# A change to a kernel

A Trainium2 kernel in raw Bass. Each change is traced through the code before it is run; then its result is given, and at the end why.

## The inputs

The reference program's inputs, by name, type and shape:

~~~text
L0_attn_x: float32 [16, 256, 128]
L0_attn_W_qkv: float32 [384, 128]
L0_attn_W_out: float32 [128, 128]
L0_ffn_centroids: float32 [16, 128]
L0_ffn_expert_biases: float32 [16]
L0_ffn_Wr: float32 [16, 128, 128]
L0_ffn_br: float32 [16, 128]
L0_ffn_Ws: float32 [2, 128, 128]
L0_ffn_bs: float32 [2, 128]
L1_attn_ln_gamma: float32 [128]
L1_attn_ln_beta: float32 [128]
L1_attn_w_qkv: float32 [128, 3072]
L1_attn_w_out: float32 [1024, 128]
L1_ffn_w1_w: float32 [512, 128]
L1_ffn_w1_s: float32 [512]
L1_ffn_w2_w: float32 [512, 128]
L1_ffn_w2_s: float32 [512]
L1_ffn_h1_w: float32 [512, 512]
L1_ffn_h1_s: float32 [512]
L1_ffn_h2_w: float32 [512, 512]
L1_ffn_h2_s: float32 [512]
L1_ffn_w3_w: float32 [128, 512]
L1_ffn_w3_s: float32 [128]
~~~

## The kernel

This version passes the check below. Parts that the changes do not touch are left out, as marked.

~~~python
import concourse.bass as bass
from concourse import mybir
from contextlib import ExitStack
def block_kernel(nc, x, w, const, out):
    F32 = mybir.dt.float32
    F32R = mybir.dt.float32r
    U32 = mybir.dt.uint32
    ALU = mybir.AluOpType
    ACT = mybir.ActivationFunctionType
    AX = mybir.AxisListType
    P = 128
    SEQS, LEN, E = x.shape
# ... lines 13 to 28 left out
    CHUNKS = 4
# ... lines 30 to 32 left out
    with ctx:
# ... lines 34 to 154 left out
        bank = [ctx.enter_context(nc.psum_tensor(f"bank{b}", [P, BLK], F32)) for b in range(8)]
# ... lines 156 to 186 left out
        def i_is(i, *ns):
            return isinstance(i, int) and i in ns
# ... lines 189 to 478 left out
        z_chain, z_stats, z_ve, z_rstd, z_xn, z_tp, z_xnT = (
            sem(n) for n in ("z_chain", "z_stats", "z_ve", "z_rstd", "z_xn", "z_tp", "z_xnT"))
# ... lines 481 to 490 left out
        EARLY_CHUNKS = 2
        FIRST_TURNS = 2 * CHUNKS - EARLY_CHUNKS
        def first_normed(c, k):
            if c < EARLY_CHUNKS:
                return zxn[:, c, k, :]
            return xg[:, 2 * (c - EARLY_CHUNKS) + k // 4, k % 4 * P:(k % 4 + 1) * P]
        def first_apply_vector(dve, c):
            dve.wait_ge(z_rstd, c + 1)
            for k in range(CHUNK):
                ins = nc.vector.tensor_scalar(first_normed(c, k), X[:, c * CHUNK + k, :],
                                              zmv[:, c % 2, k, 0:1], zrstd[:, c % 2, k:k + 1],
                                              ALU.subtract, ALU.mult)
            ins.then_inc(z_xn, 1)
# ... lines 504 to 516 left out
        def first_turn_scalar(act, c):
# ... lines 518 to 520 left out
            ins.then_inc(z_xnT, 1)
        def late_turn_tensor(pe, c, half):
            pe.wait_ge(z_xn, c + 1)
            pe.wait_ge(z_xnT, EARLY_CHUNKS + 2 * (c - EARLY_CHUNKS) + half)
            for k in range(4 * half, 4 * half + 4):
                ins = nc.tensor.transpose(Y[:, k % 4 * P:(k % 4 + 1) * P], first_normed(c, k), ident[:, :])
            ins.then_inc(z_tp, 1)
        def late_turn_scalar(act, c, half):
            act.wait_ge(z_tp, EARLY_CHUNKS + 2 * (c - EARLY_CHUNKS) + half + 1)
            nc.scalar.activation(XnT[:, (2 * c + half) * BLK:(2 * c + half + 1) * BLK], Y[:, :], ACT.Copy)\
                .then_inc(z_xnT, 1)
# ... lines 532 to 1024 left out
        def _(sp):
# ... lines 1026 to 1038 left out
            for c in range(EARLY_CHUNKS, CHUNKS):
# ... lines 1040 to 1064 left out
        def _(pool):
# ... lines 1066 to 1068 left out
            for c in range(EARLY_CHUNKS):
                first_rstd_pool(pool, c)
            pool.wait_ge(z_xnT, 1)
            pool_xT(pool, LA, 0, 0)
            pool_xT(pool, LA, 1, 1)
            first_rstd_pool(pool, EARLY_CHUNKS)
            def la_step(i, p):
# ... lines 1076 to 1078 left out
                if i_is(i, 0):
                    first_rstd_pool(pool, EARLY_CHUNKS + 1)
                if i_is(i, 2):
                    pool.wait_ge(z_xnT, FIRST_TURNS)
# ... lines 1083 to 1131 left out
                if kind == "v":
                    continue
                sa_rope_pool(pool, 0, 0, a, kind)
                if (a, kind) in SA_FIRST_ROUNDS:
                    norm_pool(pool, 2, SEQS - 1, SA_FIRST_ROUNDS.index((a, kind)))
            def sa_step(i, p):
                more = not (i_is(i, SEQS - 1))
                for a in range(QUADS):
                    two = behind(i, 2)
                    if a == 0 and two is not None:
                        rstd_pool(pool, 3, two, 0)
                    if a == 1 and two is not None:
                        residual_pool(pool, 3, two)
                    if a == 2 and two is not None:
                        rstd_pool(pool, 3, two, 1)
                    if a == SA_INPUT_SLOT and not i_is(i, SEQS - 2, SEQS - 1):
                        sa_input_pool(pool, i + 2, p)
                    if i_is(i, SEQS - 1):
                        if a == 0:
                            pool.wait_ge(s_w[FFN], 16 * 7)
                            pool.wait_ge(c_junit, SEQS * UNITS_S)
                            pool.wait_ge(c_exp, QUAD * QUADS * (SEQS - 1))
                        ffn_weights_pool(pool, WEIGHT_SLOTS[a][:1])
                    sa_norm_pool(pool, i, a, 0)
                    if i_is(i, SEQS - 1):
                        ffn_weights_pool(pool, WEIGHT_SLOTS[a][1:])
                    if more:
                        sa_rope_pool(pool, i + 1, 1 - p, a, "q")
                    if more:
                        sa_rope_pool(pool, i + 1, 1 - p, a, "k")
            over_sequences(pool, sa_step, 4)
            for i in (SEQS - 2, SEQS - 1):
                for k in range(ROUNDS[3]):
                    norm_pool(pool, 3, i, k)
            def ffn_step(i, p):
                if not (i_is(i, 0)):
                    norm_pool(pool, 4, i - 1, 0)
            over_sequences(pool, ffn_step)
            norm_pool(pool, 4, SEQS - 1, 0)
        @block.vector
        def _(dve):
            chains = [Chain(dve, v_chain[r], n) for r, n in enumerate(
                (norm_marks(0), norm_marks(1), norm_marks(2), norm_marks(3), norm_marks(4)))]
            def run_piece(r, pieces, k, i, p):
                ch = chains[r]
                if k == 0:
                    ch.begin(i)
                ch.i = i
                pieces[k](i, p)
                if k == len(pieces) - 1:
                    ch.end()
            nc.vector.memset(va.rearrange("p a t c -> p (a t c)"), 0.0).then_inc(s_va, 1)
            nc.vector.memset(state.rearrange("p h c -> p (h c)"), 0.0).then_inc(s_va, 1)
            dve.wait_ge(s_va, 2)
            nc.vector.memset(va.rearrange("p a t (h c) -> p (a t h) c", c=HW)[:, :, LA_D:VA], 1.0).then_inc(s_va, 1)
            for c in range(EARLY_CHUNKS):
                first_stats_vector(dve, c)
            for c in range(EARLY_CHUNKS):
                first_apply_vector(dve, c)
            first_stats_vector(dve, EARLY_CHUNKS)
            dve.wait_ge(s_const, 16 * 7)
            for part in range(2):
                la_feat_vector(dve, 0, 0, part)
            n1 = norm_vector(dve, 1, chains[1], lambda p: Yt)
            def la_step(i, p):
                more, live = not i_is(i, SEQS - 1, SEQS), not i_is(i, SEQS)
                if not i_is(i, 0):
                    la_state_vector(dve, i - 1)
                if more:
                    la_feat_vector(dve, i + 1, 1 - p, 0)
                if not i_is(i, 0):
                    la_divide_vector(dve, i - 1, 0)
                if i_is(i, 0):
                    first_apply_vector(dve, EARLY_CHUNKS)
                if not i_is(i, 0, 1, 2):
                    run_piece(1, n1, 3, i - LA_TURN_LAG, 1 - p)
                if live:
                    for g in range(1, LA_GROUPS):
                        la_mask_vector(dve, i, 0, g)
                if more:
# ... lines 1212 to 1217 stand in the diff
                    la_divide_vector(dve, i - 1, 1)
                if not i_is(i, 0, 1):
                    run_piece(1, n1, 1, i - LA_LAG, p)
                if live:
                    for g in range(1, LA_GROUPS):
# ... lines 1223 to 1230 stand in the diff
                if i_is(i, 3):
                    dve.wait_ge(s_wsh, 1)
                    dve.wait_ge(s_ident, 16)
                    nc.vector.scalar_tensor_tensor(Wsh[:, :], Wsh[:, :], 0.5, ident[:, :], ALU.mult, ALU.add)\
                        .then_inc(s_wsh, 1)
            over_sequences(dve, la_step, 4)
            rch = Chain(dve, b_rch, MOE_ROUTER_MARKS)
            rch.begin(0)
            dve.wait_ge(s_gp, 2)
            for part in range(MOE_EXP_PART):
                moe_router_vector(dve, rch, 0, 0, part)
            la_state_vector(dve, SEQS - 1)
            la_divide_vector(dve, SEQS - 1, 0)
            run_piece(1, n1, 3, SEQS - 3, 1)
            for part in range(MOE_EXP_PART, MOE_ROUTER_PARTS):
                moe_router_vector(dve, rch, 0, 0, part)
            rch.end()
            run_piece(1, n1, 0, SEQS - 2, 0)
            la_divide_vector(dve, SEQS - 1, 1)
            run_piece(1, n1, 1, SEQS - 2, 0)
            moe_low_vector(dve, 0, 0)
            moe_scaled_vector(dve, 0, 0)
            moe_scaled_vector(dve, 0, 1)
            run_piece(1, n1, 2, SEQS - 2, 0)
            moe_scaled_vector(dve, 0, 2)
            run_piece(1, n1, 3, SEQS - 2, 0)
            rch.begin(1)
            for part in range(MOE_EXP_PART):
                moe_router_vector(dve, rch, 1, 1, part)
            n2 = norm_vector(dve, 2, chains[2], moe_y, XPAIRS, fine=True)
            def moe_step(i, p):
                for what, part in MOE_ORDER:
                    if what == "norm":
                        if not i_is(i, 0):
                            if i_is(i, 1) and part == len(n2) - 1:
                                dve.wait_ge(n_tp[1], SEQS)
                            run_piece(2, n2, part, i - 1, 1 - p)
                        elif part in MOE_LAST_NORM:
                            run_piece(1, n1, MOE_LAST_NORM.index(part), SEQS - 1, 1)
                    if what == "early" and not i_is(i, SEQS - 2, SEQS - 1):
                        if part == 0:
                            rch.begin(i + 2)
                        rch.i = i + 2
                        moe_router_vector(dve, rch, i + 2, p, part)
                    if what == "late" and not i_is(i, SEQS - 1):
                        rch.i = i + 1
                        moe_router_vector(dve, rch, i + 1, 1 - p, part)
                    if what == "pair":
                        moe_scaled_vector(dve, i, part)
                    if what == "low" and not i_is(i, SEQS - 1):
                        moe_low_vector(dve, i + 1, 1 - p)
                    if what == "next" and not i_is(i, SEQS - 1):
                        moe_scaled_vector(dve, i + 1, part)
            over_sequences(dve, moe_step)
            for a, kind in FIRST_UNITS:
                if kind == "v":
                    continue
                for part in range(2):
                    sa_rope_vector(dve, 0, a, kind, first_bank(a, kind), part)
                if (a, kind) in SA_FIRST_PIECES:
                    k = SA_FIRST_PIECES.index((a, kind))
                    for piece in ((k // 2 * 3, k // 2 * 3 + 1) if k % 2 == 0 else (k // 2 * 3 + 2,)):
                        run_piece(2, n2, piece, SEQS - 1, 1)
            ffn_row_vector(dve)
            ffn_ternary_vector(dve)
            n3 = norm_vector(dve, 3, chains[3], lambda p: ysb, T)
            def sa_step(i, p):
                for a in range(QUADS):
                    last = before(i, p, a)
                    more = not i_is(i, SEQS - 1)
                    for j in range(2):
                        sa_max_vector(dve, i, a, j)
                    if last:
                        for j in range(2, 4):
                            sa_turn_vector(dve, last[0], last[2], j)
                    for j in range(2, 4):
                        sa_max_vector(dve, i, a, j)
                    sa_rec_vector(dve, i, a, 0)
                    if more:
                        for part in range(2):
                            sa_rope_vector(dve, i + 1, a, "q", UB_["q"], part)
                    sa_rec_vector(dve, i, a, 1)
                    if more:
                        for part in range(2):
                            sa_rope_vector(dve, i + 1, a, "k", UB_["k"], part)
                    else:
                        if a == QUADS - 1:
                            ffn_input_vector(dve, 0)
                        ffn_weights_vector(dve, WEIGHT_SLOTS[a])
                    k, back = SA_PIECES[a]
                    of = behind(i, back)
                    if of is not None:
                        run_piece(3, n3, k, of, p if back == 2 else 1 - p)
            over_sequences(dve, sa_step, 4)
            for j in range(2, 4):
                sa_turn_vector(dve, SEQS - 1, QUADS - 1, j)
            nc.vector.tensor_scalar(s1h[:, :], fs[:, 0, :], 0.5, None, ALU.mult).then_inc(s_fs, 1)
            dve.wait_ge(s_fs, 1)
            nc.vector.tensor_tensor(s12[:, :], s1h[:, :], fs[:, 1, :], ALU.mult).then_inc(s_fs, 1)
            dve.wait_ge(s_fs, 2)
            run_piece(3, n3, 1, SEQS - 2, 0)
            ffn_in_vector(dve, 0)
            for k in range(2, len(n3)):
                run_piece(3, n3, k, SEQS - 2, 0)
            for k in range(2):
                run_piece(3, n3, k, SEQS - 1, 1)
            n4 = norm_vector(dve, 4, chains[4], lambda p: yf[:, p, :, :])
            def ffn_step(i, p):
                more, behind = not i_is(i, SEQS - 1), not i_is(i, 0)
                if i_is(i, 0):
                    ffn_input_vector(dve, 1)
                for m in range(2):
                    dve.wait_ge(d_a1, 2 * i + m + 1)
                    if m == 0:
                        dve.wait_ge(d_m2, reached(2 * i))
                    ffn_split_vector(dve, i, m, f1, f1S, d_fhi, d_fs)
                if i_is(i, 0):
                    for k in range(2, len(n3)):
                        run_piece(3, n3, k, SEQS - 1, 1)
                if more:
                    ffn_in_vector(dve, i + 1)
                if behind:
                    ffn_out_vector(dve, i - 1, 1 - p)
                    run_piece(4, n4, 0, i - 1, 1 - p)
                if not i_is(i, SEQS - 2, SEQS - 1):
                    ffn_input_vector(dve, i + 2)
                if behind:
                    run_piece(4, n4, 1, i - 1, 1 - p)
            over_sequences(dve, ffn_step)
            ffn_out_vector(dve, SEQS - 1, 1)
            for k in range(len(n4)):
                run_piece(4, n4, k, SEQS - 1, 1)
        @block.scalar
        def _(act):
            for c in range(EARLY_CHUNKS):
                first_turn_scalar(act, c)
            act.wait_ge(s_va, 3)
            la_exp_scalar(act, 0)
            la_v_scalar(act, 0, 0)
            la_blocks_scalar(act, 0, 0)
            def la_step(i, p):
                more, live = not i_is(i, SEQS - 1, SEQS), not i_is(i, SEQS)
                if more:
                    la_exp_scalar(act, i + 1)
                if live:
                    la_mask_scalar(act, i, 0)
                if more:
# ... lines 1378 to 1385 stand in the diff
                    la_blocks_scalar(act, i + 1, 1 - p)
                if live:
# ... lines 1388 to 1398 stand in the diff
            moe_router_scalar(act, 0, 0)
            la_sums_scalar(act, SEQS - 1, 1)
            norm_scalar(act, 1, SEQS - 3, TB[:, 0:LEN])
            moe_gates_scalar(act, 0, 0)
            la_turn_scalar(act, SEQS - 1)
            norm_scalar(act, 1, SEQS - 2, TB[:, 0:LEN])
            act.wait_ge(s_w[SA], 16 * 4)
            moe_far_scalar(act, 0, FAR)
            moe_router_scalar(act, 1, 1)
            def moe_step(i, p):
                more = not i_is(i, SEQS - 1, SEQS)
                if not i_is(i, 0, 1):
                    norm_scalar(act, 2, i - 2)
                if i_is(i, 1):
                    norm_scalar(act, 1, SEQS - 1)
                if more:
                    moe_gates_scalar(act, i + 1, 1 - p)
                if not i_is(i, SEQS):
                    moe_far_scalar(act, i, 4 + FAR)
                if not i_is(i, SEQS - 2, SEQS - 1, SEQS):
                    moe_router_scalar(act, i + 2, p)
                if more:
                    moe_far_scalar(act, i + 1, FAR)
                if i_is(i, 0, 1, 2):
                    ffn_excess_scalar(act, SEQS - 3 + i, 1 - p)
            over_sequences(act, moe_step, 4)
            moe_step(SEQS, 0)
            for a in range(QUADS):
                sa_v_scalar(act, 0, 0, a, first_bank(a, "v"))
            norm_scalar(act, 2, SEQS - 1)
            def sa_step(i, p):
                for a in range(QUADS):
                    last = before(i, p, a)
                    for j in range(QUAD):
                        sa_exp_scalar(act, i, a, j)
                        if j == 1 and not i_is(i, SEQS - 1):
                            sa_v_scalar(act, i + 1, 1 - p, a, UB_["v"])
                    sa_norm_scalar(act, i, a, 1)
                    if a == SA_NT_SLOT and behind(i, 2) is not None:
                        norm_scalar(act, 3, i - 2, out_bank(i)[:, 0:LEN])
                    for j in range(2, 4):
                        sa_norm_scalar(act, i, a, j)
                    if a in SA_Y_SLOTS and not i_is(i, 0):
                        sa_out_scalar(act, i - 1, SA_Y_SLOTS.index(a), out_bank(i))
                    for j in range(2):
                        sa_turn_scalar(act, i, a, j)
                    if last:
                        sa_pv_scalar(act, *last)
            over_sequences(act, sa_step, 4)
            act.wait_ge(s_fs, 2)
            ffn_in_scalar(act, 0)
            sa_pv_scalar(act, SEQS - 1, 1, QUADS - 1)
            act.wait_ge(c_y, T * SEQS)
            for t in range(T):
                sa_out_scalar(act, SEQS - 1, t, VB[:, t * E:(t + 1) * E])
            def gelu(i, product, dst, written, done):
                for m in range(2):
                    act.wait_ge(written, 2 * i + m + 1)
                    for k in range(2):
                        ob = 2 * m + k
                        ins = nc.scalar.activation(dst[:, ob, :], HB[m][:, k * LEN:(k + 1) * LEN], ACT.Gelu,
                                                   scale=fs[:, 2 + product, ob:ob + 1])
                    ins.then_inc(done, 1)
            def ffn_step(i, p):
                act.wait_ge(d_fs, reached(2 * i))
                gelu(i, 0, f1, d_m1, d_a1)
                if i_is(i, 0):
                    norm_scalar(act, 3, SEQS - 2)
                if not (i_is(i, SEQS - 1)):
                    ffn_in_scalar(act, i + 1)
                if i_is(i, 0):
                    norm_scalar(act, 3, SEQS - 1)
                act.wait_ge(d_y, reached(i))
                gelu(i, 1, f2, d_m2, d_a2)
            over_sequences(act, ffn_step)
        @block.tensor
        def _(pe):
            pe.wait_ge(s_ident, 16)
            for c in range(EARLY_CHUNKS):
                first_turn_tensor(pe, c)
            pe.wait_ge(s_w[LA], 32)
            la_qk_tensor(pe, 0, 0)
            la_v_tensor(pe, 0, 0)
            la_qk_tensor(pe, 1, 1)
            pe.wait_ge(z_xnT, EARLY_CHUNKS)
            def la_step(i, p):
                more, live = not i_is(i, SEQS - 1, SEQS), not i_is(i, SEQS)
                if live:
                    la_scores_tensor(pe, i, p, 0)
                if more:
                    la_v_tensor(pe, i + 1, 1 - p)
                if not i_is(i, 0):
                    la_sums_tensor(pe, i - 1, 1 - p, 1)
                if not i_is(i, 0, 1):
                    la_out_tensor(pe, i - 2)
                if not i_is(i, 0, 1, 2):
# ... lines 1495 to 1502 stand in the diff
                    la_scores_tensor(pe, i, p, 1)
                if i_is(i, SEQS - 1):
                    pe.wait_ge(s_w[MOE], 16 * 4)
                    pe.wait_ge(a_feat, SEQS)
                    moe_router_tensor(pe, 0, 0)
# ... lines 1508 to 1520 stand in the diff
            over_sequences(pe, la_step, 4)
            la_sums_tensor(pe, SEQS - 1, 1, 1)
            pe.wait_ge(a_state, SEQS)
            norm_tensor(pe, 1, SEQS - 3, TB)
            la_out_tensor(pe, SEQS - 2)
            la_back_tensor(pe, SEQS - 1, 1)
            moe_gates_tensor(pe, 0, 0)
            pe.wait_ge(n_xnT[1], SEQS - 2)
            la_turn_tensor(pe, SEQS - 1)
            pe.wait_ge(s_wsh, 2)
            pe.wait_ge(s_sel, 1)
            pe.wait_ge(s_brlo, 1)
            for k in range(FAR):
                moe_spread_tensor(pe, 0, 0, k)
            la_out_tensor(pe, SEQS - 1)
            norm_tensor(pe, 1, SEQS - 2, TB)
            pe.wait_ge(n_xnT[1], SEQS - 1)
            moe_spread_tensor(pe, 0, 0, FAR)
            moe_router_tensor(pe, 1, 1)
            def moe_step(i, p):
                more = not i_is(i, SEQS - 1)
                moe_shared_tensor(pe, i, p)
                for k in range(XPAIRS):
                    moe_pair_tensor(pe, i, p, k)
                    if k < 4:
                        moe_spread_tensor(pe, i, p, k + 4)
                    elif more:
                        moe_spread_tensor(pe, i + 1, 1 - p, k - 4)
                    if k == 0 and i_is(i, 1):
                        norm_tensor(pe, 1, SEQS - 1)
                    if k == 0 and not i_is(i, 0, 1):
                        if i_is(i, 2):
                            pe.wait_ge(n_xnT[1], SEQS)
                        norm_tensor(pe, 2, i - 2)
                    if k == 2 and more:
                        moe_gates_tensor(pe, i + 1, 1 - p)
                    if k == 4 and not i_is(i, SEQS - 2, SEQS - 1):
                        moe_router_tensor(pe, i + 2, p)
            over_sequences(pe, moe_step, 4)
            norm_tensor(pe, 2, SEQS - 2)
            pe.wait_ge(c_w, BLOCKS)
            for a, kind in FIRST_UNITS:
                sa_first_wait(pe, a, kind)
                for p in range(2):
                    if first_bank(a, kind) is YB_M[p]:
                        pe.wait_ge(n_yn[2], SEQS - 1 + p)
                sa_unit_tensor(pe, 0, 0, a, kind, first_bank(a, kind))
            norm_tensor(pe, 2, SEQS - 1)
            pe.wait_ge(c_jv, ROPES)
            pe.wait_ge(c_js, VS)
            pe.wait_ge(n_xnT[2], SEQS)
            ffn_count_tensor(pe)
            def sa_step(i, p):
                for a in range(QUADS):
                    n = i * QUADS + a
                    last = before(i, p, a)
                    more = not i_is(i, SEQS - 1)
                    if more or a == 0:
                        sa_scores_tensor(pe, i, p, a)
                    if last:
                        sa_turn_tensor(pe, last[0], last[2], 2)
                        if not more and a - 1 in SA_Y_SLOTS:
                            pe.wait_ge(y_ready[SA], T * (i - 1) + SA_Y_SLOTS.index(a - 1) + 1)
                        sa_turn_tensor(pe, last[0], last[2], 3)
                    if i_is(i, 0) and a == 0:
                        pe.wait_ge(d_ternary, 1)
                    if more:
                        pe.wait_ge(c_pta, reached(2 * n))
                        sa_unit_tensor(pe, i + 1, 1 - p, a, "v", UB_["v"])
                    if last:
                        sa_pv_tensor(pe, *last, 0)
                    if more:
                        pe.wait_ge(c_ptv, reached(2 * (n - 1) + 1))
                        sa_unit_tensor(pe, i + 1, 1 - p, a, "q", UB_["q"])
                        pe.wait_ge(c_ptv, reached(2 * (n - 1) + 2))
                        sa_unit_tensor(pe, i + 1, 1 - p, a, "k", UB_["k"])
                    if last:
                        sa_pv_tensor(pe, *last, 1)
                    if a in SA_Y_SLOTS and not i_is(i, 0):
                        if more:
# ... lines 1601 to 1721 left out
~~~

## The check

Each version is built for the chip and then run in the instruction-level simulator with its race detector on. The run must end, and the outputs must be finite and agree with the reference within bounds. A version can fail by a data race, a semaphore race, a deadlock, NaN or inf, wrong values, a read of memory that it has not written, or a refusal by the build. The simulator fills memory that was never written with NaN and refuses most reads of bytes that still belong to an earlier tile. The race detector takes semaphore waits and drains, with what follows from them, as order. Queue order serves between TensorE's matmuls and transposes, except in the row-tile case below; on another engine it does not order a compute instruction's write after an earlier compute instruction's read, whatever the distance. It also counts as data races, when nothing orders them, two engines on one PSUM bank and 32-partition quadrant, reads included; two matmuls from different row tiles of one tiling mode into one bank and quadrant; and two Pool instructions in which different Q7 cores both read or both write the same 16 partitions, the cores being counted from each operand's start partition. A wait on an engine's compute instruction covers its earlier compute instructions. Most reads of SBUF or PSUM bytes last written under another tensor's name are refused, padding included.

## Change 1, to the kernel above

~~~diff
--- before.py
+++ after.py
@@ -1212,6 +1212,8 @@
                     la_feat_vector(dve, i + 1, 1 - p, 1)
                 if i_is(i, 0):
                     first_stats_vector(dve, EARLY_CHUNKS + 1)
+                if i_is(i, 1):
+                    first_apply_vector(dve, EARLY_CHUNKS + 1)
                 if not i_is(i, 0, 1):
                     run_piece(1, n1, 0, i - LA_LAG, p)
                 if not i_is(i, 0):
@@ -1223,8 +1225,6 @@
                         la_mask_vector(dve, i, 1, g)
                 if not i_is(i, 0, 1):
                     run_piece(1, n1, 2, i - LA_LAG, p)
-                if i_is(i, 0):
-                    first_apply_vector(dve, EARLY_CHUNKS + 1)
                 if i_is(i, 2):
                     dve.wait_ge(s_w[MOE], 16 * 4)
                     nc.vector.tensor_tensor(Wsh[:, :], WsT[:, 0, :], WsT[:, 1, :], ALU.add).then_inc(s_wsh, 1)
@@ -1378,8 +1378,8 @@
                     la_v_scalar(act, i + 1, 1 - p)
                 if not i_is(i, 0):
                     la_sums_scalar(act, i - 1, 1)
-                if i_is(i, 0, 1):
-                    late_turn_scalar(act, EARLY_CHUNKS + i, 0)
+                if i_is(i, 0):
+                    late_turn_scalar(act, EARLY_CHUNKS, 0)
                 if not i_is(i, 0, 1, 2):
                     norm_scalar(act, 1, i - LA_TURN_LAG, TB[:, 0:LEN])
                 if more:
@@ -1388,11 +1388,15 @@
                     la_mask_scalar(act, i, 1)
                 if not i_is(i, 0):
                     la_turn_scalar(act, i - 1)
-                if i_is(i, 0, 1):
-                    late_turn_scalar(act, EARLY_CHUNKS + i, 1)
+                if i_is(i, 0):
+                    late_turn_scalar(act, EARLY_CHUNKS, 1)
+                if i_is(i, 1):
+                    late_turn_scalar(act, EARLY_CHUNKS + 1, 0)
                 if live:
                     la_ktok_scalar(act, i)
                     la_sums_scalar(act, i, 0)
+                if i_is(i, 1):
+                    late_turn_scalar(act, EARLY_CHUNKS + 1, 1)
                 if not i_is(i, 0, 1, 2):
                     ffn_excess_scalar(act, i - LA_LAG - 1, 1 - p)
             over_sequences(act, la_step, 4)
@@ -1495,8 +1499,8 @@
                     pe.wait_ge(a_va, at_most_all(i + 2))
                     pe.wait_ge(a_state, i)
                     norm_tensor(pe, 1, i - LA_TURN_LAG, TB)
-                if i_is(i, 0, 1):
-                    late_turn_tensor(pe, EARLY_CHUNKS + i, 0)
+                if i_is(i, 0):
+                    late_turn_tensor(pe, EARLY_CHUNKS, 0)
                 if not i_is(i, 0):
                     la_back_tensor(pe, i - 1, 1)
                 if live:
@@ -1508,13 +1512,17 @@
                 if not i_is(i, 0):
                     pe.wait_ge(n_xnT[1], reached(i - LA_TURN_LAG + 1))
                     la_turn_tensor(pe, i - 1)
-                if i_is(i, 0, 1):
-                    late_turn_tensor(pe, EARLY_CHUNKS + i, 1)
+                if i_is(i, 0):
+                    late_turn_tensor(pe, EARLY_CHUNKS, 1)
+                if i_is(i, 1):
+                    late_turn_tensor(pe, EARLY_CHUNKS + 1, 0)
                 if live:
                     la_sums_tensor(pe, i, p, 0)
                     la_ktok_tensor(pe, i, p)
                 if not i_is(i, SEQS - 2, SEQS - 1, SEQS):
                     la_qk_tensor(pe, i + 2, p)
+                if i_is(i, 1):
+                    late_turn_tensor(pe, EARLY_CHUNKS + 1, 1)
                 if live:
                     la_state_tensor(pe, i, p)
                     la_back_tensor(pe, i, 0)
~~~

### Trace

1. Hunks in order.
- Vector, two hunks: `first_apply_vector(dve, EARLY_CHUNKS + 1)`, chunk 3, moves from late step 0 to step 1, after `la_feat_vector(.., 1)`. It touches X, `zmv`, `zrstd`, `xg`, `z_rstd` and `z_xn`.
- Scalar, first hunk: the early slot keeps only chunk 2 half 0.
- Scalar, second hunk: chunk 2 half 1 stays in place. Chunk 3 half 0 goes after `la_turn_scalar(act, 0)`, and half 1 after `la_sums_scalar(act, 1, 0)`. These touch bank Y, XnT, `z_tp` and `z_xnT`.
- Tensor, two hunks: the same split. Chunk 3 half 0 follows `la_turn_tensor(pe, 0)`; half 1 follows `la_qk_tensor(pe, 3, 1)` and precedes `la_state_tensor(pe, 1, 1)`. These touch Y, `xg`, `z_xn`, `z_xnT` and `z_tp`.

2. Counts. `FIRST_TURNS = 2 * CHUNKS - EARLY_CHUNKS` is 6.
- `z_xnT` receives 1 and 2 from the early turns, 3 and 4 from chunk 2 in step 0, and 5 and 6 from chunk 3 in step 1.
- Tensor chunk 3 half 0 waits `z_xn` >= 4 and `z_xnT` >= 4; half 1 waits `z_xnT` >= 5.
- Scalar half 0 waits `z_tp` >= 2+2+0+1 = 5, and half 1 waits 6.
Each engine still issues the halves in the same order, so every wait threshold has one meaning. No semaphore race appears in these lines.

3. Does the moved apply have its inputs?
- `dve.wait_ge(z_rstd, c + 1)` is 4. Pool runs `first_rstd_pool(pool, EARLY_CHUNKS + 1)` in its step 0, after the statistics that Vector writes in step 0, which stay there.
- `zmv[:, c % 2]` is slot 1, written for chunk 3 in step 0. No further chunk uses that slot.
- The destination `xg[:, 2 * (c - EARLY_CHUNKS) + k // 4, ...]` is rows 2 and 3, while chunk 2 has rows 0 and 1, so the two chunks do not overlap.
- The operands are those of the old call, two per-partition scalars with a tensor input.
The inputs are ready and the call is legal.

4. Can the new positions deadlock?
- Vector in step 1: state 0, feat of sequence 2, divide(0, 0), mask(1, 0), feat part 1, apply(3), then divide(0, 1).
- Tensor in step 1: scores(1, 0), v(2), sums(0, 1), back(0, 1), scores(1, 1), turn(0), late(3, 0), sums(1, 0), ktok(1), qk(3), late(3, 1), state, back.
- The apply needs Pool and earlier Vector work. Late(3, 0) needs the apply, which Vector issues before divide(0, 1).
- Scalar in step 1: turn(0), late(3, 0), ktok(1), sums(1, 0), late(3, 1). Tensor issues the matching products in the order turn, late, sums, ktok, qk, late. Late(3, 1) on Tensor needs `z_xnT` = 5, signalled by Scalar's late(3, 0), which needs only Tensor's late(3, 0).
No cycle shows in the printed order.

5. Does anyone read chunk 3 of XnT too early? `HB[m][:, k * LEN:(k + 1) * LEN]` with k up to 1, in a bank of `BLK` columns, suggests LEN = 256. A chunk of 1024 tokens is then four sequences, and chunk 3 holds sequences 12 to 15. Pool executes `pool.wait_ge(z_xnT, FIRST_TURNS)` at step 2, which covers all six turns before its later copies. `la_qk_tensor(pe, 3, 1)` in step 1 concerns chunk 0. The data are available in time.

6. Bank Y between the two late halves: the half 1 transpose overwrites columns that Scalar read for half 0. `pe.wait_ge(z_xnT, 5)` comes from that Scalar activation's completion, so this pair is ordered. The transposes between late(2, 1) and late(3, 0) are ordered by `z_xnT` >= 4.

7. Who uses Y next after late(3, 1)? Scalar's activation reads `Y[:, :]` and signals `z_xnT` = 6. The norm of stage 1 is built with `lambda p: Yt`, a name that points to the same bank, although its definition is left out. The block's output product, `la_out_tensor(pe, i - 2)`, is then the writer, first at step 2 with sequence 0. Tensor's path to it after late(3, 1) is state(1), back(1, 0), scores(2, 0), v(3), sums(1, 1), then la_out(0). Which wait on that path implies `z_xnT` = 6?

8. Before the change, Scalar read Y for half 1 ahead of `la_ktok_scalar(act, 1)` and `la_sums_scalar(act, 1, 0)`. A Tensor wait on either covers the earlier read, since a wait on an engine's compute instruction covers its earlier compute instructions. `la_state_tensor(pe, 1, 1)` would consume the ktok copy, and `la_sums_tensor(pe, 1, .., 1)` would reuse what sums(1, 0) drained.

9. After the change the Y read comes after both. The next Scalar instructions are all from step 2: `la_exp_scalar(act, 3)`, `la_mask_scalar(act, 2, 0)`, `la_v_scalar(act, 3, ..)` and `la_sums_scalar(act, 1, 1)`.
- scores(2, 0) needs the exponentials of sequence 2, made in step 1 ahead of the late turns.
- v(3) needs its bank drained by v(2), also early in step 1.
- sums(1, 1) needs mask(1, 1) and sums(1, 0), both before the moved read.
- la_out(0) needs `la_turn_scalar(act, 0)`, which is likewise before it.
By data flow, none of these requires a Scalar instruction issued after the read.

10. Could Pool supply the order? Its wait for 6 is in its step 2, and the copy that follows would feed `la_qk_tensor(pe, 4, 0)`, which Tensor issues after la_out(0). Vector's `la_state_vector(dve, 1)` follows Tensor's state(1), and nothing printed there waits on `z_xnT`. The printed call site of la_out adds no wait; its body is left out and might hold one, so the gap is likely but not certain.

11. What the gap would mean: Tensor writes bank Y while Scalar may still be reading it. The Trainium skill's PSUM page states that two engines on one bank and quadrant at once raise a collision, and that the hardware does not arbitrate. Tensor queue order gives nothing against Scalar.

12. Other moves: removing the apply from step 0 removes a `z_rstd` >= 4 wait there, but the same wait comes in step 1 before anything printed needs it. Tensor's old half 0 slot ahead of back(0, 1) is now empty in step 1. Its waits on `z_xn` 4 and `z_xnT` 4 move later, and back and scores work on their own operands. Whether a left-out helper leaned on them cannot be seen.

13. Weighing: counts, inputs and progress hold. The riskiest place is the last read of Y, which has moved behind the Scalar instructions that seemed to cover it, ahead of la_out(0) in step 2. No printed line restores that order. The forecast is a data race on the Y bank, with doubt left by the unseen body of `la_out_tensor` and the unseen definition of `Yt`.

Verdict before the run: it fails with a data race (chance of passing: 42 in 100).

### Result

The version failed with a data race.

~~~text
PsumBankConflict: PSUM bank conflict (core 0): PE WRITE(bank0) and the earlier Activation READ(bank0) both use PSUM bank 0, partitions 0-31, and nothing orders them: the earlier instruction is Activation instruction #36 and engine PE is only synchronized with Activation instructions through #35.
Prior Instruction I-4537 : ACT Activation wait:S[z_tp]>=6 out=[dt.float32@XnT_set+3584:[[4096, 128], [1, 512]]] in=[dt.float32@bank0_set:[[512, 128], [1, 512]], 0, 1, 0] func=ActivationFunctionType.Copy  update:S[z_xnT]++1
Current Instruction I-6869 :  PE Matmult wait:S[n_yn1]>=0 out=[dt.float32@bank0_set:[[512, 128], [1, 128]]] in=[dt.float32@la_out_set:[[128, 128], [1, 128]], dt.float32@la_work_set+11168:[[12288, 128], [1, 128]]] start_tensor_calc=True stop_tensor_calc=True tile_size=(128, 128) tile_position=(0, 0) 
~~~

## Trying a fix

Steps 7 to 9 found it. The reader, `z_tp` >= 6, is chunk 3's half 1 activation, Activation #36; PE's `la_out_set` product writes bank0 synchronized only through #35. Tensor needs `z_xnT` >= `FIRST_TURNS` (6) before `la_out_tensor` at step 2; both moved turns can stay.

~~~diff
--- before.py
+++ after.py
@@ -1495,4 +1495,6 @@
                     la_sums_tensor(pe, i - 1, 1 - p, 1)
                 if not i_is(i, 0, 1):
+                    if i_is(i, 2):
+                        pe.wait_ge(z_xnT, FIRST_TURNS)
                     la_out_tensor(pe, i - 2)
                 if not i_is(i, 0, 1, 2):
~~~

The sixth increment of `z_xnT` comes from the reading activation itself, so the wait covers that read and the earlier ones. Scalar reaches it in step 1 after Tensor's matching transpose, which precedes the new wait, so no cycle should arise. The count stops at 6, so the threshold has one meaning. What remains is a second conflict hidden behind the first, in left-out users of `xg` or bank Y; that seems unlikely. Chance of passing: 86 in 100.

The patched version passed the check.

The run confirms that `pe.wait_ge(z_xnT, FIRST_TURNS)` at step 2 closes the gap in the simulator, though the patched version was not run on a chip. It cures the fault: the sixth increment belongs to the last read of bank Y by a late turn, so no more order is added than the bank needs. It gives up only the unsafe overlap of that read with la_out(0), and keeps every moved turn.

## Why change 1 failed

The rule is that two engines on one PSUM bank and quadrant need order. The check counts a breach as a data race, and the Trainium skill's PSUM page adds that the hardware does not arbitrate.

Before the change the read stood ahead of `la_ktok_scalar(act, i)` and `la_sums_scalar(act, i, 0)`, and later Tensor waits on that work likely covered it. On a chip an overlap raises an error and can return wrong data; whether the timing meets was not run.

The trace in hindsight. The forecast of a data race was right. Steps 7 to 9 decided it, and the message bears out their conclusion.

Steps 8 and 9 rested on left-out helper bodies, step 7 on the left-out definition of `Yt`, and step 5 on an inferred LEN. The message's 512-column write at offset 3584 of a 4096-wide XnT fits the last half of chunk 3.

The result settles step 10's doubt: the output product's matmul carries only the wait `n_yn1` >= 0, and nothing before it orders Tensor past the read. The pass of the patched version shows no deadlock and no semaphore race in the simulator with the moved turns in place.

To carry over. When a PSUM read is moved later on its engine, find the next access to that bank and quadrant on each other engine, reads included. Check that a wait which that access passes, directly or through another engine, covers the read's new place, not only the work that used to follow it.
